# Key norms for the attention output taken from the diagonal of the masked Gram matrix, with the semaphores, transfers and step order that go with it

A Trainium2 kernel in raw Bass, reviewed for correctness before it was run.

## The reference

~~~python
import numpy as np
import jax
import jax.numpy as jnp
def _softmax(x, axis=-1):
    return jax.nn.softmax(x, axis=axis)
def _gelu(x):
    return jax.nn.gelu(x, approximate=True)
def _silu(x):
    return jax.nn.silu(x)
def _sigmoid(x):
    return jax.nn.sigmoid(x)
def _layernorm(x, axis=-1, eps=1e-05):
    m = jnp.mean(x, axis=axis, keepdims=True)
    v = jnp.var(x, axis=axis, keepdims=True)
    return (x - m) / jnp.sqrt(v + eps)
def _scatter_add(tgt, idx, src, axis=0):
    return tgt.at[idx].add(src)
def _segment_sum(src, seg, n):
    return jax.ops.segment_sum(src, seg, n)
kernel_name = 'mk_seq_postln_d1_jaxref_r4_ac0502'
def setup_inputs(seed: int=0):
    np.random.seed(seed)
    _w = jnp.asarray
    def _L0_attn_setup():
        import jax, jax.numpy as jnp
        import numpy as np
        B, L, D, H = (4, 1024, 256, 16)
        LN_EPS = 1e-05
        def _gated_delta_rule(q, k, v, lam, beta, d):
            def step(S, inp):
                k_t, v_t, q_t = inp
                S = lam * S
                u = beta * (v_t - jnp.einsum('kv,k->v', S, k_t))
                S = S + k_t[:, None] * u[None, :]
                o = jnp.einsum('kv,k->v', S, q_t)
                return (S, o)
            def scan_one(k_h, v_h, q_h):
                S0 = jnp.zeros((d, d), dtype=q.dtype)
                _, o = jax.lax.scan(step, S0, (k_h, v_h, q_h))
                return o
            return jax.vmap(scan_one)(k, v, q)
        key = jax.random.key(seed)
        k0, k1 = jax.random.split(key, 2)
        x = jax.random.normal(k0, (B, L, D), dtype=jnp.float32)
        W = jax.random.normal(k1, (D, D), dtype=jnp.float32) / jnp.sqrt(D).astype(jnp.float32)
        ln_gamma = jnp.ones((D,), dtype=jnp.float32)
        ln_beta = jnp.zeros((D,), dtype=jnp.float32)
        eta = jnp.asarray(0.01, dtype=jnp.float32)
        lam_logit = jnp.asarray(np.log(0.99) - np.log(0.01), dtype=jnp.float32)
        return {'x': x, 'W': W, 'ln_gamma': ln_gamma, 'ln_beta': ln_beta, 'eta': eta, 'lam_logit': lam_logit}
    _L0_attn_in = _L0_attn_setup()
    def _L0_ffn_setup():
        import jax, jax.numpy as jnp
        import numpy as np
        DIM = 256
        HIDDEN = 768
        SCALE = 1.0 / 127.0
        def _dequant(w_int, dtype):
            return w_int.astype(dtype) * jnp.asarray(SCALE, dtype)
        key = jax.random.key(seed)
        k_x, k_g, k_u, k_d = jax.random.split(key, 4)
        x = jax.random.normal(k_x, (4, 512, DIM), dtype=jnp.float32)
        w_gate = jax.random.randint(k_g, (HIDDEN, DIM), -127, 128, dtype=jnp.int32)
        w_up = jax.random.randint(k_u, (HIDDEN, DIM), -127, 128, dtype=jnp.int32)
        w_down = jax.random.randint(k_d, (DIM, HIDDEN), -127, 128, dtype=jnp.int32)
        return {'x': x, 'w_gate': w_gate, 'w_up': w_up, 'w_down': w_down}
    _L0_ffn_in = _L0_ffn_setup()
    _d = {'L0_attn_x': _L0_attn_in['x'], 'L0_attn_W': _L0_attn_in['W'], 'L0_attn_ln_gamma': _L0_attn_in['ln_gamma'], 'L0_attn_ln_beta': _L0_attn_in['ln_beta'], 'L0_attn_eta': _L0_attn_in['eta'], 'L0_attn_lam_logit': _L0_attn_in['lam_logit'], 'L0_ffn_w_gate': _L0_ffn_in['w_gate'], 'L0_ffn_w_up': _L0_ffn_in['w_up'], 'L0_ffn_w_down': _L0_ffn_in['w_down']}
    _x0 = _d['L0_attn_x']
    _d['L0_attn_x'] = jax.random.normal(jax.random.fold_in(jax.random.key(seed), 1), (8, 2048, 256), dtype=_x0.dtype)
    del _x0
    return _d
def reference(L0_attn_x, L0_attn_W, L0_attn_ln_gamma, L0_attn_ln_beta, L0_attn_eta, L0_attn_lam_logit, L0_ffn_w_gate, L0_ffn_w_up, L0_ffn_w_down):
    def _L0_attn_ref(x, W, ln_gamma, ln_beta, eta, lam_logit):
        import jax, jax.numpy as jnp
        import numpy as np
        B, L, D, H = (4, 1024, 256, 16)
        LN_EPS = 1e-05
        def _gated_delta_rule(q, k, v, lam, beta, d):
            def step(S, inp):
                k_t, v_t, q_t = inp
                S = lam * S
                u = beta * (v_t - jnp.einsum('kv,k->v', S, k_t))
                S = S + k_t[:, None] * u[None, :]
                o = jnp.einsum('kv,k->v', S, q_t)
                return (S, o)
            def scan_one(k_h, v_h, q_h):
                S0 = jnp.zeros((d, d), dtype=q.dtype)
                _, o = jax.lax.scan(step, S0, (k_h, v_h, q_h))
                return o
            return jax.vmap(scan_one)(k, v, q)
        Bx, Lx, Dx = x.shape
        d = Dx // H
        lam = jax.nn.sigmoid(lam_logit)
        beta = eta * (1.0 - lam) / d
        x_act = jnp.tanh(x)
        static_out = jnp.einsum('bld,ed->ble', x_act, W)
        def to_heads(t):
            return t.reshape(Bx, Lx, H, d).transpose(0, 2, 1, 3).reshape(Bx * H, Lx, d)
        q = to_heads(x_act)
        k = q
        v = to_heads(static_out)
        o = _gated_delta_rule(q, k, v, lam, beta, d)
        o_dyn = o.reshape(Bx, H, Lx, d).transpose(0, 2, 1, 3).reshape(Bx, Lx, Dx)
        y = static_out + o_dyn
        mu = jnp.mean(y, axis=-1, keepdims=True)
        var = jnp.mean(jnp.square(y - mu), axis=-1, keepdims=True)
        return (y - mu) * jax.lax.rsqrt(var + LN_EPS) * ln_gamma + ln_beta
    def _L0_ffn_ref(x, w_gate, w_up, w_down):
        import jax, jax.numpy as jnp
        import numpy as np
        DIM = 256
        HIDDEN = 768
        SCALE = 1.0 / 127.0
        def _dequant(w_int, dtype):
            return w_int.astype(dtype) * jnp.asarray(SCALE, dtype)
        wg = _dequant(w_gate, x.dtype)
        wu = _dequant(w_up, x.dtype)
        wd = _dequant(w_down, x.dtype)
        gate = jnp.einsum('bsd,hd->bsh', x, wg)
        up = jnp.einsum('bsd,hd->bsh', x, wu)
        h = jax.nn.silu(gate) * up
        return jnp.einsum('bsh,dh->bsd', h, wd)
    x = L0_attn_x
    x = _layernorm(x + _L0_attn_ref(x, L0_attn_W, L0_attn_ln_gamma, L0_attn_ln_beta, L0_attn_eta, L0_attn_lam_logit), axis=-1)
    x = _layernorm(x + _L0_ffn_ref(x, L0_ffn_w_gate, L0_ffn_w_up, L0_ffn_w_down), axis=-1)
    return x
_drawn_inputs = setup_inputs
def setup_inputs(seed=0):
    import zlib
    import numpy as np
    out = dict(_drawn_inputs(seed))
    spreads = {'L0_attn_ln_gamma': (1.0, 0.2), 'L0_attn_ln_beta': (0.0, 0.1)}
    factors = {}
    for name, (base, spread) in spreads.items():
        noise = np.random.default_rng([zlib.crc32(name.encode()), seed]).standard_normal(out[name].shape)
        drawn = base * np.exp(spread * noise) if base else spread * noise
        out[name] = jnp.asarray(drawn.astype(out[name].dtype))
    for name, factor in factors.items():
        out[name] = (out[name] * factor).astype(out[name].dtype)
    return out
~~~

## The kernel before

This version passed the check below.

Parts that the change does not touch are left out, as marked.

~~~python
from contextlib import ExitStack
import concourse.bass as bass
from concourse import mybir
F32 = mybir.dt.float32
F16 = mybir.dt.float16
I32 = mybir.dt.int32
ALU = mybir.AluOpType
ACT = mybir.ActivationFunctionType
AX = mybir.AxisListType
P = 128
B, L, D = 8, 2048, 256
H, DH = 16, 16
C = P // B
NW = 4
T = NW * C
NS = L // T
TOK = NW * P
HID = 768
NHT = HID // P
LN_EPS = 1e-5
W_SCALE = 1.0 / 127.0
XS = 2048.0
WS = 1024.0
KS = 4096.0
TS = 256.0
RS = 64.0
SS = 1024.0
HS = 0.25
def build(nc, x, W, ln_gamma, ln_beta, eta, lam_logit, w_gate, w_up, w_down, out):
    ctx = ExitStack()
    with ctx:
        def sb(name, shape, dt=F32):
            return ctx.enter_context(nc.sbuf_tensor(name, shape, dt))
        def sem(name):
            return ctx.enter_context(nc.semaphore(name))
# ... lines 36 to 41 left out
        lnb = sb("lnb", [P, D])
        sc = sb("sc", [P, 8])
        ETA, LOGIT, OML, LAM, BETA, NBETA, BETAS, BETAR = range(8)
        powers = sb("powers", [P, C + 1])
        dcol = sb("dcol", [P, 1])
        kcol = sb("kcol", [P, 1])
        nmask = sb("nmask", [P, C, C])
        mhalf = sb("mhalf", [P, NW])
        by_d = sb("by_d", [P, NW])
        by_16d = sb("by_16d", [P, NW])
        minus = sb("minus", [P, NW])
        eps = sb("eps", [P, NW])
        epsq = sb("epsq", [P, NW])
        xa = sb("xa", [P, NW, D])
        k16 = sb("k16", [P, 2, H, DH, 2, 2], F16)
        nb = sb("nb", [P, 2, NW, H])
        xt = sb("xt", [P, 2, 2, B, C, NW], F16)
        E = [sb(f"e{p}", [P, 2, H, B, C, NW], F16) for p in range(2)]
        gs = sb("gs", [P, H, C, NW])
        gh = sb("gh", [P, C, C, NW])
        xb = sb("xb", [P, 2, H, C, NW], F16)
        tt = sb("tt", [P, C, C, NW])
        tmp = gs[:, 0:C - 1, :, :]
        t16 = sb("t16", [P, 2, C, C, 2, 2], F16)
        tb = sb("tb", [P, 2, H, B, C, 2, 2], F16)
        kb = sb("kb", [P, 2, H, B, DH, 2, 2], F16)
        v = sb("v", [P, 2, NW, D])
        S = sb("S", [P, D])
        S16 = sb("S16", [P, 2, D], F16)
        R = sb("R", [P, D])
        Sp = sb("Sp", [P, D])
        R16 = sb("R16", [P, 2, D], F16)
# ... lines 74 to 95 left out
        hlo = sb("hlo", [P, NHT, TOK], F16)
        pc = ctx.enter_context(nc.psum_tensor("pc", [P, 512], F32))
        pc2 = pc[:, :].rearrange("p (z d) -> p z d", z=2)
        pf = [ctx.enter_context(nc.psum_tensor(f"pf{i}", [P, 512], F32)) for i in range(2)]
        pg = [ctx.enter_context(nc.psum_tensor(f"pg{i}", [P, 512], F32)) for i in range(2)]
        pu = [ctx.enter_context(nc.psum_tensor(f"pu{i}", [P, 512], F32)) for i in range(2)]
        pd = ctx.enter_context(nc.psum_tensor("pd", [P, 512], F32))
        scr_x = nc.dram_tensor("scr_x", [2, 2, P, B, T], F16).ap()
        scr_g = nc.dram_tensor("scr_g", [H, B, C, T], F32).ap()
        scr_t = nc.dram_tensor("scr_t", [2, H, B, C, T], F16).ap()
        PER = dict(
            xin=64, xa=1, xtp=2, xth=2, xt=2,
            sq=1, nr=1, nb=1, k16h=2, k16=2,
            xtd=32, e=128, xb=128, vp=2, v=2,
            gp=4, ga=4, g=4, gd=16, gh=16,
            tf=29, tc=1, t1=1,
            t16h=2, t16=2, td0=16, td1=16, tb0=128, tb1=128, kb0=128, kb1=128,
            kp=4, r1=4, r0=4, rh=4, r=4,
            tp=4, uh=4, u0=4, u=4,
            sl=4, sp=4, s1=4, s0=4, sh=4, s=4,
            y0=4, y1=4, y=4,
            xr=64, xrb=1,
            bs1=4, ba1=4, mm1=1, ve1=1, rs1=1, nm1=1, yn=4, yg=1, res=4,
# ... lines 119 to 121 left out
        SEM = {name: sem("s_" + name) for name in PER}
# ... lines 123 to 128 left out
        s_w = sem("s_w")
        s_hop = sem("s_hop")
        s_pool0 = sem("s_pool0")
        s_c = sem("s_c")
        s_a0 = sem("s_a0")
        s_ps = sem("s_ps")
        s_wt = sem("s_wt")
        def n_of(name, q, k=None):
            k = PER[name] if k is None else k
            if k <= 0:
                q, k = q - 1, k + PER[name]
            return q * PER[name] + k if q >= 0 else 0
        FIRST, LAST = -3, NS + 3
        def x1_of(q):
            return xa if q == NS - 1 else xr
        def live(q):
            return 0 <= q < NS
        def later(q):
            return 1 <= q < NS
        PARTS = [(0, 0), (0, 1), (1, 0), (1, 1)]
# ... lines 149 to 198 left out
        def pe_transpose_keys(pe, q, p, half):
            if half == 0:
                pe.wait_ge(SEM["xa"], n_of("xa", q))
            pe.wait_ge(SEM["v"], n_of("v", q - 1, half + 1))
            for n in range(NW):
                last = pe.transpose(pf[half][:, n * P:(n + 1) * P], xa[:, n, half * P:(half + 1) * P], ident[:, :])
            last.then_inc(SEM["xtp"], 1)
        def pe_transpose_x1(pe, q, p, half):
            if half == 0:
# ... lines 208 to 312 left out
        def dve_rest_high(dve, q, p, w):
# ... lines 314 to 316 left out
            dve.scalar_tensor_tensor(R[:, :], pc[:, 0:D], dcol[:, 0:1], v[:, p, w, :],
                                     ALU.mult, ALU.add).then_inc(SEM["r1"], 1)
        def dve_rest_sum(dve, q, p, w):
            dve.wait_ge(SEM["r1"], n_of("r1", q, w + 1))
            dve.scalar_tensor_tensor(Sp[:, :], pc[:, D:2 * D], dcol[:, 0:1], R[:, :],
                                     ALU.mult, ALU.add).then_inc(SEM["r0"], 1)
        def dve_rest_low(dve, q, p, w):
            dve.wait_ge(SEM["r0"], n_of("r0", q, w + 1))
# ... lines 325 to 331 left out
        def dve_update_low(dve, q, p, w):
            dve.wait_ge(SEM["u0"], n_of("u0", q, w + 1))
            dve.scalar_tensor_tensor(U16[:, w % 2, 1, :], pc[:, D:2 * D], 1.0 / TS, R[:, :], ALU.mult, ALU.add)\
               .then_inc(SEM["u"], 1)
        def dve_state_high(dve, q, p, w):
            dve.wait_ge(SEM["sp"], n_of("sp", q, w + 1))
            dve.wait_ge(SEM["sl"], n_of("sl", q, w + 1))
            dve.scalar_tensor_tensor(Sp[:, :], pc[:, 0:D], sc[:, BETAS:BETAS + 1], S[:, :],
                                     ALU.mult, ALU.add).then_inc(SEM["s1"], 1)
        def dve_state_sum(dve, q, p, w):
            dve.wait_ge(SEM["s1"], n_of("s1", q, w + 1))
            dve.scalar_tensor_tensor(S[:, :], pc[:, D:2 * D], sc[:, BETAS:BETAS + 1], Sp[:, :],
                                     ALU.mult, ALU.add).then_inc(SEM["s0"], 1)
        def dve_state_low(dve, q, p, w):
            dve.wait_ge(SEM["s0"], n_of("s0", q, w + 1))
# ... lines 347 to 351 left out
            dst = xt[:, half].rearrange("p z b i n -> p z (b i) n")
            dve.wait_ge(SEM["xth"], n_of("xth", q, half + 1))
            dve.scalar_tensor_tensor(dst[:, 1], src, KS, dst[:, 0], ALU.mult, ALU.subtract).then_inc(SEM["xt"], 1)
        def dve_scale_keys(dve, q, p, g):
            src = xa[:, 2 * g:2 * g + 2, :].rearrange("p m c -> p c m")
            dst = k16[:, g].rearrange("p h k z m -> p z (h k) m")
            dve.wait_ge(SEM["k16h"], n_of("k16h", q, g + 1))
            dve.scalar_tensor_tensor(dst[:, 1], src, kcol[:, 0:1], dst[:, 0], ALU.mult, ALU.subtract)\
               .then_inc(SEM["k16"], 1)
        def dve_square_sums(dve, q, p):
            dve.wait_ge(SEM["y1"], n_of("y1", q - 2))
            dve.wait_ge(SEM["sq"], n_of("sq", q))
            dve.tensor_reduce(nb[:, p, :, :], xa[:, :, :].rearrange("p n (h k) -> p n h k", h=H),
                              AX.X, ALU.add).then_inc(SEM["nr"], 1)
        def dve_key_norms(dve, q, p):
            dve.wait_ge(SEM["nr"], n_of("nr", q))
            dve.tensor_scalar(nb[:, p, :, :], nb[:, p, :, :], sc[:, BETAR:BETAR + 1], -0.5 / RS,
                              ALU.mult, ALU.add).then_inc(SEM["nb"], 1)
        def dve_mask_gram(dve, q, p):
            dve.wait_ge(SEM["gh"], n_of("gh", q))
            dve.tensor_tensor(gh[:, :, :, :], gh[:, :, :, :],
                              nmask[:, :, :, None].to_broadcast([P, C, C, NW]), ALU.mult)\
               .then_inc(SEM["tf"], 1)
        def dve_gram(dve, q, p, n):
            dve.wait_ge(SEM["ga"], n_of("ga", q, n + 1))
            dve.scalar_tensor_tensor(gs[:, :, :, n], pf[n % 2][:, :].rearrange("p (h z j) -> p z h j", h=H, z=2)[:, 1],
                                     1.0 / (KS * KS), gs[:, :, :, n], ALU.mult, ALU.add).then_inc(SEM["g"], 1)
        def dve_invert_scale(dve, q, p, j):
            m, i = slice(0, j), slice(j + 1, C)
            if j == 1:
                dve.wait_ge(SEM["tc"], n_of("tc", q))
            else:
                dve.wait_ge(SEM["tf"], n_of("tf", q, 2 * j - 1))
            dve.tensor_tensor(tmp[:, m, 0:C - 1 - j, :],
                              tt[:, m, j:j + 1, :].to_broadcast([P, j, C - 1 - j, NW]),
                              gh[:, i, j, :][:, None].to_broadcast([P, j, C - 1 - j, NW]), ALU.mult)\
               .then_inc(SEM["tf"], 1)
        def dve_invert_add(dve, q, p, j):
            m, i = slice(0, j), slice(j + 1, C)
            dve.wait_ge(SEM["tf"], n_of("tf", q, 2 * j))
            dve.tensor_tensor(tt[:, m, i, :], tt[:, m, i, :], tmp[:, m, 0:C - 1 - j, :], ALU.add)\
               .then_inc(SEM["tf"], 1)
        def dve_store_inverse(dve, q, p, g):
            src = tt[:, :, :, 2 * g:2 * g + 2].rearrange("p j i m -> p (j i) m")
# ... lines 396 to 429 left out
        def dve_add_ffn(dve, q, p, n):
            if n % 2 == 0:
                dve.wait_ge(SEM["dn"], n_of("dn", q, n // 2 + 1))
            dve.scalar_tensor_tensor(x1_of(q)[:, n, :], pd[:, (n % 2) * D:(n % 2 + 1) * D], W_SCALE / HS, x1_of(q)[:, n, :],
                                     ALU.mult, ALU.add, accum_out=sm3[:, n:n + 1]).then_inc(SEM["r2"], 1)
        def dve_step(dve, s, p):
            if live(s - 1):
                dve_state_sum(dve, s - 1, 1 - p, 3)
                dve_state_low(dve, s - 1, 1 - p, 3)
                dve_statistics(dve, s - 1, 1 - p, 1)
                dve_statistics(dve, s - 1, 1 - p, 2)
            if live(s + 1):
                dve_scale_keys(dve, s + 1, 1 - p, 0)
            if live(s - 2):
                dve_multiply(dve, s - 2, p, 1)
                dve_multiply(dve, s - 2, p, 2)
            if live(s):
                dve_key_norms(dve, s, p)
                dve_store_inverse(dve, s, p, 1)
            if live(s - 1):
                dve_statistics(dve, s - 1, 1 - p, 3)
            if live(s):
                dve_rest_high(dve, s, p, 0)
            if live(s - 1):
                dve_moments(dve, s - 1, 1 - p)
            if live(s - 2):
                dve_multiply(dve, s - 2, p, 3)
# ... lines 457 to 494 left out
            if live(s + 1):
                dve_scale_keys(dve, s + 1, 1 - p, 1)
            if live(s - 2):
                dve_add_ffn(dve, s - 2, p, 2)
                dve_add_ffn(dve, s - 2, p, 3)
            if live(s):
                dve_rest_high(dve, s, p, 1)
                dve_rest_sum(dve, s, p, 1)
                dve_rest_low(dve, s, p, 1)
            if live(s + 1):
                dve_square_sums(dve, s + 1, 1 - p)
            if live(s):
                dve_update_high(dve, s, p, 1)
                dve_update_low(dve, s, p, 1)
                dve_statistics(dve, s, p, 0)
                dve_state_high(dve, s, p, 1)
                dve_state_sum(dve, s, p, 1)
                dve_state_low(dve, s, p, 1)
            if live(s + 1):
                dve_mask_gram(dve, s + 1, 1 - p)
            if live(s):
# ... lines 516 to 585 left out
        def act_rest(act, q, p, w):
            act.wait_ge(SEM["r1"], n_of("r1", q, w + 1))
            act.activation(R16[:, 0, :], R[:, :], ACT.Copy, scale=RS).then_inc(SEM["rh"], 1)
        def act_update(act, q, p, w):
            act.wait_ge(SEM["tp"], n_of("tp", q, w + 1))
            act.wait_ge(SEM["y0"], n_of("y0", q, w - 1))
            act.activation(U16[:, w % 2, 0, :], pc[:, 0:D], ACT.Copy, scale=1.0 / TS).then_inc(SEM["uh"], 1)
        def act_state(act, q, p, w):
            act.wait_ge(SEM["s1"], n_of("s1", q, w + 1))
            act.activation(S16[:, 0, :], Sp[:, :], ACT.Copy, scale=SS).then_inc(SEM["sh"], 1)
        def act_decay(act, q, p, w):
            act.wait_ge(SEM["s"], n_of("s", q, w))
            act.activation(S[:, :], S[:, :], ACT.Copy, scale=powers[:, C:C + 1]).then_inc(SEM["sl"], 1)
        def act_activate(act, q, p):
            act.wait_ge(SEM["xin"], n_of("xin", q))
            act.activation(xa[:, :, :], xa[:, :, :], ACT.Tanh).then_inc(SEM["xa"], 1)
        def act_square(act, q, p):
            act.wait_ge(SEM["k16"], n_of("k16", q))
            act.wait_ge(SEM["xtp"], n_of("xtp", q))
            act.activation(xa[:, :, :], xa[:, :, :], ACT.Square).then_inc(SEM["sq"], 1)
        def act_transpose_keys(act, q, p, half):
            src = pf[half][:, :].rearrange("p (n t) -> p t n", n=NW)
            dst = xt[:, half].rearrange("p z b i n -> p z (b i) n")
            act.wait_ge(SEM["xtp"], n_of("xtp", q, half + 1))
            if half == 0:
                act.wait_ge(SEM["vp"], n_of("vp", q - 1))
                act.wait_ge(SEM["xtd"], n_of("xtd", q - 1))
            act.activation(dst[:, 0], src, ACT.Copy, scale=KS).then_inc(SEM["xth"], 1)
        def act_scale_keys(act, q, p, g):
            src = xa[:, 2 * g:2 * g + 2, :].rearrange("p m c -> p c m")
            dst = k16[:, g].rearrange("p h k z m -> p z (h k) m")
            if g == 0:
                act.wait_ge(SEM["xa"], n_of("xa", q))
            act.wait_ge(SEM[f"kb{g}"], n_of(f"kb{g}", q - 1))
            act.activation(dst[:, 0], src, ACT.Copy, scale=kcol[:, 0:1]).then_inc(SEM["k16h"], 1)
        def act_static_out(act, q, p, g):
            act.wait_ge(SEM["vp"], n_of("vp", q, g + 1))
# ... lines 623 to 628 left out
        def act_gram(act, q, p, n):
            act.wait_ge(SEM["gp"], n_of("gp", q, n + 1))
            if n == 0:
                act.wait_ge(SEM["gd"], n_of("gd", q - 1))
                act.wait_ge(SEM["tf"], n_of("tf", q - 1))
            act.activation(gs[:, :, :, n], pf[n % 2][:, :].rearrange("p (h z j) -> p z h j", h=H, z=2)[:, 0],
                           ACT.Copy, scale=1.0 / (KS * KS)).then_inc(SEM["ga"], 1)
        def act_mask_gram(act, q, p):
            act.wait_ge(SEM["tf"], n_of("tf", q, 1))
            act.wait_ge(SEM["t16"], n_of("t16", q - 1))
            act.activation(tt[:, :, :, :], gh[:, :, :, :].rearrange("p i j n -> p j i n"), ACT.Copy)\
               .then_inc(SEM["tc"], 1)
        def act_store_inverse(act, q, p, g):
            src = tt[:, :, :, 2 * g:2 * g + 2].rearrange("p j i m -> p (j i) m")
            dst = t16[:, g].rearrange("p j i z m -> p z (j i) m")
            if g == 0:
                act.wait_ge(SEM["tf"], n_of("tf", q))
                act.wait_ge(SEM["t1"], n_of("t1", q))
            act.wait_ge(SEM[f"td{g}"], n_of(f"td{g}", q - 1))
            act.activation(dst[:, 0], src, ACT.Copy, scale=TS).then_inc(SEM["t16h"], 1)
        def act_attention_norm(act, q, p, n):
            if n == 0:
                act.wait_ge(SEM["nm1"], n_of("nm1", q))
            act.activation(v[:, p, n, :], v[:, p, n, :], ACT.Identity, bias=nm1[:, n:n + 1],
                           scale=rs1[:, n:n + 1]).then_inc(SEM["yn"], 1)
        def act_variance(act, q, p, z, n):
            x_, to, nq, va = ((res, v[:, p], nq2, va2), (x1_of(q), v[:, 1 - p], nq3, va3))[z - 2]
            if n == 0:
                act.wait_ge(SEM[f"mq{z}"], n_of(f"mq{z}", q))
                if z == 2 and q == NS - 1:
                    act.wait_ge(SEM["nr"], n_of("nr", q))
                    act.wait_ge(SEM["k16"], n_of("k16", q))
                elif z == 3 and q < NS - 1:
                    act.wait_ge(SEM["res"], n_of("res", q + 1))
            act.activation(to[:, n, :], x_[:, n, :], ACT.Square, bias=nq[:, n:n + 1], scale=1.0 / 16,
                           accum_out=va[:, n:n + 1]).then_inc(SEM[f"va{z}"], 1)
        def act_first_norm(act, q, p, n):
            if n == 0:
                act.wait_ge(SEM["nm2"], n_of("nm2", q))
                if q < NS - 1:
# ... lines 669 to 692 left out
        def act_step(act, s, p):
# ... lines 694 to 727 left out
                act_update(act, s, p, 0)
            if live(s + 1):
                act_gram(act, s + 1, 1 - p, 3)
            if live(s):
                act_state(act, s, p, 0)
            if live(s + 1):
                act_scale_keys(act, s + 1, 1 - p, 1)
            if live(s):
                act_decay(act, s, p, 1)
            if live(s + 1):
                act_square(act, s + 1, 1 - p)
            if live(s - 2):
                act_variance(act, s - 2, p, 3, 0)
            if live(s):
                act_rest(act, s, p, 1)
            if live(s - 2):
                act_variance(act, s - 2, p, 3, 1)
                act_variance(act, s - 2, p, 3, 2)
                act_variance(act, s - 2, p, 3, 3)
            if live(s):
# ... lines 748 to 802 left out
                act_multiply(act, s - 1, 1 - p, 0)
                act_hidden(act, s - 1, 1 - p, 1)
            if live(s):
                act_state(act, s, p, 3)
        def pool_unit_diagonal(pool, q, p):
            pool.wait_ge(SEM["tc"], n_of("tc", q))
            one = powers[:, 0:1, None].to_broadcast([P, C, NW])
            pool.tensor_tensor(tt[:, :, :, :].rearrange("p j i n -> p (j i) n")[:, 0:C * C:C + 1, :],
                               one, one, ALU.mult).then_inc(SEM["t1"], 1)
        def pool_attention_out(pool, q, p, w):
            pool.wait_ge(SEM["u"], n_of("u", q, w + 1))
            if w == 0:
                pool.wait_ge(SEM["nb"], n_of("nb", q))
            pool.wait_ge(SEM["y"], n_of("y", q, w))
            pool.tensor_tensor(bu[:, :], U16[:, w % 2, 0, :], U16[:, w % 2, 1, :], ALU.add)\
                .then_inc(SEM["y0"], 1)
            pool.wait_ge(SEM["y0"], n_of("y0", q, w + 1))
            pool.tensor_tensor(bu[:, :].rearrange("p (h d) -> p h d", h=H),
                               bu[:, :].rearrange("p (h d) -> p h d", h=H),
                               nb[:, p, w, :, None].to_broadcast([P, H, DH]), ALU.mult)\
                .then_inc(SEM["y1"], 1)
            pool.wait_ge(SEM["y1"], n_of("y1", q, w + 1))
            pool.tensor_tensor(v[:, p, w, :], v[:, p, w, :], bu[:, :], ALU.add).then_inc(SEM["y"], 1)
        def pool_mean(pool, q, p, z):
            sm, nq, nm, ready = ((sm2, nq2, nm2, "res"), (sm3, nq3, nm3, "r2"))[z - 2]
            pool.wait_ge(SEM[ready], n_of(ready, q))
            if z == 3 and q == NS - 1:
                pool.wait_ge(SEM["o"], n_of("o", q - 1))
            pool.tensor_tensor(nq[:, :], sm[:, :], by_16d[:, :], ALU.mult).then_inc(SEM[f"mq{z}"], 1)
            pool.tensor_tensor(nm[:, :], sm[:, :], by_d[:, :], ALU.mult).then_inc(SEM[f"mm{z}"], 1)
        def pool_bias(pool, q, p, z):
# ... lines 834 to 838 left out
            if z == 1:
                pool.tensor_tensor(nm[:, :], mv1[:, :, 0], minus[:, :], ALU.mult).then_inc(SEM["mm1"], 1)
            pool.tensor_tensor(rs[:, :], var, epsilon[:, :], ALU.add).then_inc(SEM[f"ve{z}"], 1)
            pool.wait_ge(SEM[f"ve{z}"], n_of(f"ve{z}", q))
            pool.tensor_tensor(rs[:, :], rs[:, :], mhalf[:, :], ALU.pow).then_inc(SEM[f"rs{z}"], 1)
# ... lines 844 to 846 left out
        def pool_attention_norm(pool, q, p):
            pool.wait_ge(SEM["yn"], n_of("yn", q))
            pool.tensor_tensor(v[:, p], v[:, p], gamma[:, None, :].to_broadcast([P, NW, D]), ALU.mult)\
                .then_inc(SEM["yg"], 1)
        def pool_multiply(pool, q, p, t):
            pool.wait_ge(SEM["hh"], n_of("hh", q, t + 1))
            pool.tensor_tensor(hlo[:, t, :], gate[:, t % 2, :], hhi[:, t, :], ALU.subtract).then_inc(SEM["hl"], 1)
        def pool_step(pool, s, p):
            if live(s - 1):
                pool_attention_out(pool, s - 1, 1 - p, 0)
            if live(s - 3):
                pool_bias(pool, s - 3, 1 - p, 3)
            if live(s - 1):
                pool_attention_out(pool, s - 1, 1 - p, 1)
            if live(s):
                pool_unit_diagonal(pool, s, p)
            if live(s - 2):
                pool_bias(pool, s - 2, p, 2)
            if live(s - 1):
                pool_attention_out(pool, s - 1, 1 - p, 2)
            if live(s - 2):
                pool_multiply(pool, s - 2, p, 0)
            if live(s - 1):
                pool_attention_out(pool, s - 1, 1 - p, 3)
            if live(s - 2):
                pool_multiply(pool, s - 2, p, 1)
                pool_multiply(pool, s - 2, p, 2)
            if live(s - 1):
# ... lines 875 to 879 left out
            if live(s - 1):
                pool_attention_norm(pool, s - 1, 1 - p)
            if live(s - 2):
                pool_mean(pool, s - 2, p, 3)
            if live(s - 1):
                pool_mean(pool, s - 1, 1 - p, 2)
        def sp_load_x(sp, q, p):
            sp.wait_ge(SEM["xtp"], n_of("xtp", q - 1))
            sp.sem_inc(s_hop, 1)
            sp.wait_ge(SEM["nr"], n_of("nr", q - 1))
            for n in range(NW):
                sp.dma_start(xa[:, n, :], x[:, q * T + n * C:q * T + (n + 1) * C, :]).then_inc(SEM["xin"], 16)
        def sp_store_keys(sp, q, p, half):
            sp.wait_ge(SEM["xt"], n_of("xt", q, half + 1))
            sp.sem_inc(s_hop, 1)
            if half == 0:
                sp.wait_ge(SEM["e"], n_of("e", q - 1))
                sp.sem_inc(s_hop, 1)
                sp.wait_ge(SEM["xb"], n_of("xb", q - 1))
            sp.dma_start(scr_x[:, half].rearrange("z p b t -> p z (b t)"),
                         xt[:, half].rearrange("p z b i n -> p z (b i n)")).then_inc(SEM["xtd"], 16)
        def sp_spread_keys(sp, q, p):
            if q == 1:
                sp.wait_ge(s_pool0, 11)
                sp.sem_inc(s_hop, 1)
            src = scr_x.rearrange("z f (h k) b t -> k (z f h) b t", k=DH)
            sp.wait_ge(SEM["xtd"], n_of("xtd", q))
            sp.sem_inc(s_hop, 1)
            sp.wait_ge(SEM["kp"], n_of("kp", q - 2))
            for b in range(B):
                sp.dma_start(E[p][DH * b:DH * (b + 1), :, :, b].rearrange("k z h i n -> k (z h) (i n)"),
                             src[:, :, b, :]).then_inc(SEM["e"], 16)
        def sp_spread_packed_keys(sp, q, p):
            src = scr_x.rearrange("z f (h k) b t -> k (z f h) b t", k=DH)
            sp.wait_ge(SEM["gp"], n_of("gp", q - 1))
            sp.sem_inc(s_hop, 1)
            sp.wait_ge(SEM["xtd"], n_of("xtd", q))
            for b in range(B):
                sp.dma_start(xb[DH * b:DH * (b + 1)].rearrange("k z h i n -> k (z h) (i n)"),
                             src[:, :, b, :]).then_inc(SEM["xb"], 16)
        def sp_store_gram(sp, q, p):
            sp.wait_ge(SEM["g"], n_of("g", q))
            sp.sem_inc(s_hop, 1)
            sp.wait_ge(SEM["gh"], n_of("gh", q - 1))
            sp.dma_start(scr_g.rearrange("h b i t -> (b i) h t"),
                         gs[:, :, :, :].rearrange("p h j n -> p h (j n)")).then_inc(SEM["gd"], 16)
        def sp_load_gram(sp, q, p):
            sp.wait_ge(SEM["gd"], n_of("gd", q))
            sp.sem_inc(s_hop, 1)
            sp.wait_ge(SEM["tf"], n_of("tf", q - 1))
            sp.dma_start(gh[:, :, :, :].rearrange("p i j n -> p (i j n)"),
                         scr_g.rearrange("h b i t -> (h b) (i t)")).then_inc(SEM["gh"], 16)
        def sp_store_inverse(sp, q, p, g):
            sp.wait_ge(SEM["t16"], n_of("t16", q, g + 1))
            sp.sem_inc(s_hop, 1)
            sp.wait_ge(SEM[f"tb{g}"], n_of(f"tb{g}", q - 1))
            sp.dma_start(scr_t[g].rearrange("h b j t -> (h b) (j t)"),
                         t16[:, g].rearrange("p j i z m -> p (j i z m)")).then_inc(SEM[f"td{g}"], 16)
        def sp_load_inverse(sp, q, p, g):
            if q == 0:
                sp.wait_ge(s_pool0, 14)
                sp.sem_inc(s_hop, 1)
            sp.wait_ge(SEM[f"td{g}"], n_of(f"td{g}", q))
            sp.sem_inc(s_hop, 1)
            sp.wait_ge(SEM["tp"], n_of("tp", q - 1, 2 * g + 2))
            for b in range(B):
                sp.dma_start(tb[C * b:C * (b + 1), g, :, b].rearrange("j h i z m -> j h (i z m)"),
                             scr_t[g, :, b].rearrange("h j t -> j h t")).then_inc(SEM[f"tb{g}"], 16)
        def sp_load_kb(sp, q, p, g):
            if q == 0:
                sp.wait_ge(s_pool0, 14)
                sp.sem_inc(s_hop, 1)
            sp.wait_ge(SEM["k16"], n_of("k16", q, g + 1))
            sp.sem_inc(s_hop, 1)
            sp.wait_ge(SEM["sp"], n_of("sp", q - 1, 2 * g + 2))
            for b in range(B):
                rows = slice(C * b, C * (b + 1))
                sp.dma_start(kb[rows, g, :, b].rearrange("i h k z m -> i h (k z m)"),
                             k16[rows, g].rearrange("i h k z m -> i h (k z m)")).then_inc(SEM[f"kb{g}"], 16)
        def sp_load_residual(sp, q, p):
            if q == 0:
                sp.wait_ge(s_ps, NJ)
                sp.sem_inc(s_hop, 1)
            sp.wait_ge(SEM["x1"], n_of("x1", q - 1))
            for n in range(NW):
                sp.dma_start(res[:, n, :], x[:, q * T + n * C:q * T + (n + 1) * C, :]).then_inc(SEM["xr"], 16)
        def sp_store_out(sp, q, p):
            for n in range(NW):
                sp.wait_ge(SEM["o"], n_of("o", q, n + 1))
                if n == 0:
                    sp.sem_inc(s_hop, 1)
                    sp.wait_ge(SEM["out"], n_of("out", q - 1))
                sp.dma_start(out[:, q * T + n * C:q * T + (n + 1) * C, :], x1_of(q)[:, n, :]).then_inc(SEM["out"], 16)
        def sp_step(sp, s, p):
            if live(s + 1):
                sp_load_kb(sp, s + 1, 1 - p, 0)
            if later(s + 2):
                sp_store_keys(sp, s + 2, p, 0)
                sp_store_keys(sp, s + 2, p, 1)
                sp_spread_packed_keys(sp, s + 2, p)
                sp_spread_keys(sp, s + 2, p)
            if live(s + 1):
                sp_store_inverse(sp, s + 1, 1 - p, 0)
            if live(s):
                sp_load_residual(sp, s, p)
            if live(s + 1):
                sp_store_inverse(sp, s + 1, 1 - p, 1)
                sp_load_inverse(sp, s + 1, 1 - p, 0)
                sp_load_kb(sp, s + 1, 1 - p, 1)
            if live(s + 2):
                sp_store_gram(sp, s + 2, p)
                sp_load_gram(sp, s + 2, p)
            if live(s + 1):
                sp_load_inverse(sp, s + 1, 1 - p, 1)
            if later(s + 3):
                sp_load_x(sp, s + 3, 1 - p)
            if live(s - 1):
                sp_store_out(sp, s - 1, 1 - p)
        def all_steps(eng, step):
            for s in range(FIRST, LAST):
                step(eng, s, s % 2)
        as_u32 = lambda a: a.bitcast(mybir.dt.uint32)
        rpowers = gate[:, 1, 0:C]
        step_of = gate[:, 1, C:2 * C]
        ctmp = gate[:, 1, 2 * C:4 * C].rearrange("p (a c) -> p a c", a=2)
# ... lines 1005 to 1012 left out
        jobs = []
        for dst, src in ((wg_t, wg32), (wu_t, wu32)):
            for half in range(2):
                for t0 in range(0, NHT, 2):
                    jobs.append(([src[:, t0 + a, half * P:(half + 1) * P] for a in range(2)],
                                 dst[:, half, t0 * P:(t0 + 2) * P]))
        for t in range(NHT):
            jobs.append(([wd32[a][:, t * P:(t + 1) * P] for a in range(2)], wd_t[:, t, :]))
        NJ = len(jobs)
        N_SETUP = 1 + 8 + 2 * C + 7 + 1 + (C - 1)
        @block.sync
        def _(eng):
            bc = lambda a, n: a.rearrange("(o n) -> o n", o=1).to_broadcast([P, n])
            sp_load_x(eng, 0, 0)
            eng.dma_start(sc[:, ETA:ETA + 1], eta.to_broadcast([P, 1])).then_inc(s_ldc, 16)
            eng.dma_start(sc[:, LOGIT:LOGIT + 1], lam_logit.to_broadcast([P, 1])).then_inc(s_ldc, 16)
            eng.dma_start(w_nat, W.rearrange("(a p) d -> p a d", p=P)).then_inc(s_ldw, 16)
            eng.dma_start(wg_nat, w_gate.rearrange("(t p) d -> p t d", p=P)).then_inc(s_ldn, 16)
            eng.dma_start(wu_nat, w_up.rearrange("(t p) d -> p t d", p=P)).then_inc(s_ldn, 16)
# ... lines 1032 to 1043 left out
        def _(eng):
# ... lines 1045 to 1061 left out
            eng.wait_ge(s_pool0, 14)
            eng.wait_ge(s_c, N_SETUP)
            eng.wait_ge(s_ldb, 32)
            all_steps(eng, pool_step)
        @block.scalar
        def _(eng):
            eng.wait_ge(s_ldc, 32)
            eng.activation(sc[:, OML:OML + 1], sc[:, LOGIT:LOGIT + 1], ACT.Sigmoid, scale=-1.0).then_inc(s_a0, 1)
            act_activate(eng, 0, 0)
            act_transpose_keys(eng, 0, 0, 0)
            act_transpose_keys(eng, 0, 0, 1)
            for j, (_, dst) in enumerate(jobs):
                eng.wait_ge(s_ps, j + 1)
                eng.activation(dst, ps[j % 2], ACT.Copy).then_inc(s_wt, 1)
            eng.wait_ge(s_c, N_SETUP)
            all_steps(eng, act_step)
        @block.vector
        def _(eng):
            n = [0]
            def link(ins):
                n[0] += 1
                ins.then_inc(s_c, 1)
                eng.wait_ge(s_c, n[0])
            eng.wait_ge(s_pool0, 2)
            eng.wait_ge(s_a0, 1)
            link(eng.tensor_scalar(sc[:, LAM:LAM + 1], sc[:, OML:OML + 1], -1.0, 1.0, ALU.mult, ALU.add))
            link(eng.tensor_tensor(sc[:, BETA:BETA + 1], sc[:, ETA:ETA + 1], sc[:, OML:OML + 1], ALU.mult))
            link(eng.tensor_scalar(sc[:, BETA:BETA + 1], sc[:, BETA:BETA + 1], 1.0 / DH, None, ALU.mult))
            link(eng.tensor_scalar(sc[:, NBETA:NBETA + 1], sc[:, BETA:BETA + 1], -1.0, None, ALU.mult))
            link(eng.tensor_scalar(sc[:, BETAS:BETAS + 1], sc[:, BETA:BETA + 1], 1.0 / (KS * RS), None, ALU.mult))
            link(eng.tensor_scalar(sc[:, BETAR:BETAR + 1], sc[:, BETA:BETA + 1], 0.5 / RS, None, ALU.mult))
            link(eng.memset(powers[:, 0:1], 1.0))
            link(eng.memset(S16[:, :, :], 0.0))
            dve_transpose_keys(eng, 0, 0, 0)
            dve_transpose_keys(eng, 0, 0, 1)
            for m in range(C):
                link(eng.tensor_scalar(powers[:, m + 1:m + 2], powers[:, m:m + 1], sc[:, LAM:LAM + 1], None,
                                       ALU.mult))
            link(eng.memset(nmask[:, :, :], 0.0))
            flat = nmask[:, :, :].rearrange("p i j -> p (i j)")
            for d in range(1, C):
                link(eng.tensor_scalar(flat[:, C * d:C * C:C + 1],
                                       powers[:, d:d + 1].to_broadcast([P, C - d]),
                                       sc[:, NBETA:NBETA + 1], None, ALU.mult))
            eng.wait_ge(s_ldn, 64)
            for nat, w32 in ((wg_nat, wg32), (wu_nat, wu32), (wd_nat[0], wd32[0]), (wd_nat[1], wd32[1])):
                eng.tensor_copy(w32, nat).then_inc(s_cast, 1)
            eng.wait_ge(s_wps, 1)
            w_ps = pu[0][:, :].rearrange("p (a d) -> p a d", a=2)
            link(eng.tensor_scalar(w_t[:, :, 0, :], w_ps, WS, None, ALU.mult))
            eng.scalar_tensor_tensor(w_t[:, :, 1, :], w_ps, WS, w_t[:, :, 0, :], ALU.mult, ALU.subtract)\
               .then_inc(s_w, 1)
            for m in range(C):
                link(eng.tensor_copy(rpowers[:, m:m + 1], powers[:, C - 1 - m:C - m]))
            link(eng.tensor_reduce(step_of[:, :], ident[:, :].rearrange("p (b i) -> p i b", b=B), AX.X, ALU.add))
            link(eng.tensor_tensor(ctmp[:, 0, :], step_of[:, :], powers[:, 1:C + 1], ALU.mult))
            link(eng.tensor_tensor(ctmp[:, 1, :], step_of[:, :], rpowers[:, :], ALU.mult))
            link(eng.tensor_reduce(dcol[:, :], ctmp[:, 0, :], AX.X, ALU.add))
            link(eng.tensor_scalar(dcol[:, :], dcol[:, :], -1.0 / (KS * SS), None, ALU.mult))
            link(eng.tensor_reduce(kcol[:, :], ctmp[:, 1, :], AX.X, ALU.add))
            link(eng.tensor_scalar(kcol[:, :], kcol[:, :], KS, None, ALU.mult))
            assert n[0] == N_SETUP
            eng.wait_ge(s_ldb, 32)
            all_steps(eng, dve_step)
# ... lines 1126 to 1146 left out
_INS = ['L0_attn_x', 'L0_attn_W', 'L0_attn_ln_gamma', 'L0_attn_ln_beta', 'L0_attn_eta', 'L0_attn_lam_logit',
        'L0_ffn_w_gate', 'L0_ffn_w_up', 'L0_ffn_w_down']
def kernel(**inputs):
# ... lines 1150 to 1154 left out
    for name in _INS:
# ... lines 1156 to 1159 left out
        args.append(nc.dram_tensor(name, a.shape, mybir.dt.from_np(a.dtype), kind="ExternalInput").ap())
    args.append(nc.dram_tensor("y_out", (B, L, D), F32, kind="ExternalOutput").ap())
# ... lines 1162 to 1165 left out
~~~

## The change

The squared key norms that scale the attention output already sit on the diagonal of the Gram matrix, so the separate square on ScalarE and the reduction on VectorE are dropped. The mask keeps the diagonal with a factor of one. GpSimd turns it into the scaled norms `nd`, and two small DMAs through `scr_n` move them from the (head, batch) layout to the (batch, step) layout of `nb`. Since `xa` is no longer squared in place, the next load of x can start once the keys are transposed and scaled, and it moves ahead of the Gram load.

~~~diff
--- before.py
+++ after.py
@@ -53,15 +53,16 @@
         eps = sb("eps", [P, NW])
         epsq = sb("epsq", [P, NW])
         xa = sb("xa", [P, NW, D])
         k16 = sb("k16", [P, 2, H, DH, 2, 2], F16)
-        nb = sb("nb", [P, 2, NW, H])
+        nb = sb("nb", [P, 4, H, NW])
         xt = sb("xt", [P, 2, 2, B, C, NW], F16)
         E = [sb(f"e{p}", [P, 2, H, B, C, NW], F16) for p in range(2)]
         gs = sb("gs", [P, H, C, NW])
         gh = sb("gh", [P, C, C, NW])
         xb = sb("xb", [P, 2, H, C, NW], F16)
         tt = sb("tt", [P, C, C, NW])
+        nd = sb("nd", [P, C, NW])
         tmp = gs[:, 0:C - 1, :, :]
         t16 = sb("t16", [P, 2, C, C, 2, 2], F16)
         tb = sb("tb", [P, 2, H, B, C, 2, 2], F16)
         kb = sb("kb", [P, 2, H, B, DH, 2, 2], F16)
@@ -101,12 +102,13 @@
         pu = [ctx.enter_context(nc.psum_tensor(f"pu{i}", [P, 512], F32)) for i in range(2)]
         pd = ctx.enter_context(nc.psum_tensor("pd", [P, 512], F32))
         scr_x = nc.dram_tensor("scr_x", [2, 2, P, B, T], F16).ap()
         scr_g = nc.dram_tensor("scr_g", [H, B, C, T], F32).ap()
+        scr_n = nc.dram_tensor("scr_n", [H, B, C, NW], F32).ap()
         scr_t = nc.dram_tensor("scr_t", [2, H, B, C, T], F16).ap()
         PER = dict(
             xin=64, xa=1, xtp=2, xth=2, xt=2,
-            sq=1, nr=1, nb=1, k16h=2, k16=2,
+            nd=1, kd=16, nb=16, k16h=2, k16=2,
             xtd=32, e=128, xb=128, vp=2, v=2,
             gp=4, ga=4, g=4, gd=16, gh=16,
             tf=29, tc=1, t1=1,
             t16h=2, t16=2, td0=16, td1=16, tb0=128, tb1=128, kb0=128, kb1=128,
@@ -357,17 +359,8 @@
             dst = k16[:, g].rearrange("p h k z m -> p z (h k) m")
             dve.wait_ge(SEM["k16h"], n_of("k16h", q, g + 1))
             dve.scalar_tensor_tensor(dst[:, 1], src, kcol[:, 0:1], dst[:, 0], ALU.mult, ALU.subtract)\
                .then_inc(SEM["k16"], 1)
-        def dve_square_sums(dve, q, p):
-            dve.wait_ge(SEM["y1"], n_of("y1", q - 2))
-            dve.wait_ge(SEM["sq"], n_of("sq", q))
-            dve.tensor_reduce(nb[:, p, :, :], xa[:, :, :].rearrange("p n (h k) -> p n h k", h=H),
-                              AX.X, ALU.add).then_inc(SEM["nr"], 1)
-        def dve_key_norms(dve, q, p):
-            dve.wait_ge(SEM["nr"], n_of("nr", q))
-            dve.tensor_scalar(nb[:, p, :, :], nb[:, p, :, :], sc[:, BETAR:BETAR + 1], -0.5 / RS,
-                              ALU.mult, ALU.add).then_inc(SEM["nb"], 1)
         def dve_mask_gram(dve, q, p):
             dve.wait_ge(SEM["gh"], n_of("gh", q))
             dve.tensor_tensor(gh[:, :, :, :], gh[:, :, :, :],
                               nmask[:, :, :, None].to_broadcast([P, C, C, NW]), ALU.mult)\
@@ -443,9 +436,8 @@
             if live(s - 2):
                 dve_multiply(dve, s - 2, p, 1)
                 dve_multiply(dve, s - 2, p, 2)
             if live(s):
-                dve_key_norms(dve, s, p)
                 dve_store_inverse(dve, s, p, 1)
             if live(s - 1):
                 dve_statistics(dve, s - 1, 1 - p, 3)
             if live(s):
@@ -500,11 +492,8 @@
             if live(s):
                 dve_rest_high(dve, s, p, 1)
                 dve_rest_sum(dve, s, p, 1)
                 dve_rest_low(dve, s, p, 1)
-            if live(s + 1):
-                dve_square_sums(dve, s + 1, 1 - p)
-            if live(s):
                 dve_update_high(dve, s, p, 1)
                 dve_update_low(dve, s, p, 1)
                 dve_statistics(dve, s, p, 0)
                 dve_state_high(dve, s, p, 1)
@@ -598,12 +587,8 @@
             act.activation(S[:, :], S[:, :], ACT.Copy, scale=powers[:, C:C + 1]).then_inc(SEM["sl"], 1)
         def act_activate(act, q, p):
             act.wait_ge(SEM["xin"], n_of("xin", q))
             act.activation(xa[:, :, :], xa[:, :, :], ACT.Tanh).then_inc(SEM["xa"], 1)
-        def act_square(act, q, p):
-            act.wait_ge(SEM["k16"], n_of("k16", q))
-            act.wait_ge(SEM["xtp"], n_of("xtp", q))
-            act.activation(xa[:, :, :], xa[:, :, :], ACT.Square).then_inc(SEM["sq"], 1)
         def act_transpose_keys(act, q, p, half):
             src = pf[half][:, :].rearrange("p (n t) -> p t n", n=NW)
             dst = xt[:, half].rearrange("p z b i n -> p z (b i) n")
             act.wait_ge(SEM["xtp"], n_of("xtp", q, half + 1))
@@ -655,9 +640,9 @@
             x_, to, nq, va = ((res, v[:, p], nq2, va2), (x1_of(q), v[:, 1 - p], nq3, va3))[z - 2]
             if n == 0:
                 act.wait_ge(SEM[f"mq{z}"], n_of(f"mq{z}", q))
                 if z == 2 and q == NS - 1:
-                    act.wait_ge(SEM["nr"], n_of("nr", q))
+                    act.wait_ge(SEM["xtp"], n_of("xtp", q))
                     act.wait_ge(SEM["k16"], n_of("k16", q))
                 elif z == 3 and q < NS - 1:
                     act.wait_ge(SEM["res"], n_of("res", q + 1))
             act.activation(to[:, n, :], x_[:, n, :], ACT.Square, bias=nq[:, n:n + 1], scale=1.0 / 16,
@@ -733,10 +718,8 @@
             if live(s + 1):
                 act_scale_keys(act, s + 1, 1 - p, 1)
             if live(s):
                 act_decay(act, s, p, 1)
-            if live(s + 1):
-                act_square(act, s + 1, 1 - p)
             if live(s - 2):
                 act_variance(act, s - 2, p, 3, 0)
             if live(s):
                 act_rest(act, s, p, 1)
@@ -808,8 +791,13 @@
             pool.wait_ge(SEM["tc"], n_of("tc", q))
             one = powers[:, 0:1, None].to_broadcast([P, C, NW])
             pool.tensor_tensor(tt[:, :, :, :].rearrange("p j i n -> p (j i) n")[:, 0:C * C:C + 1, :],
                                one, one, ALU.mult).then_inc(SEM["t1"], 1)
+        def pool_key_norms(pool, q, p):
+            pool.wait_ge(SEM["tf"], n_of("tf", q, 1))
+            pool.wait_ge(SEM["kd"], n_of("kd", q - 1))
+            pool.tensor_scalar(nd[:, :, :], gh[:, :, :, :].rearrange("p i j n -> p (i j) n")[:, 0:C * C:C + 1, :],
+                               sc[:, BETAR:BETAR + 1], -0.5 / RS, ALU.mult, ALU.add).then_inc(SEM["nd"], 1)
         def pool_attention_out(pool, q, p, w):
             pool.wait_ge(SEM["u"], n_of("u", q, w + 1))
             if w == 0:
                 pool.wait_ge(SEM["nb"], n_of("nb", q))
@@ -818,9 +806,9 @@
                 .then_inc(SEM["y0"], 1)
             pool.wait_ge(SEM["y0"], n_of("y0", q, w + 1))
             pool.tensor_tensor(bu[:, :].rearrange("p (h d) -> p h d", h=H),
                                bu[:, :].rearrange("p (h d) -> p h d", h=H),
-                               nb[:, p, w, :, None].to_broadcast([P, H, DH]), ALU.mult)\
+                               nb[:, q % 4, :, w, None].to_broadcast([P, H, DH]), ALU.mult)\
                 .then_inc(SEM["y1"], 1)
             pool.wait_ge(SEM["y1"], n_of("y1", q, w + 1))
             pool.tensor_tensor(v[:, p, w, :], v[:, p, w, :], bu[:, :], ALU.add).then_inc(SEM["y"], 1)
         def pool_mean(pool, q, p, z):
@@ -858,11 +846,13 @@
                 pool_bias(pool, s - 3, 1 - p, 3)
             if live(s - 1):
                 pool_attention_out(pool, s - 1, 1 - p, 1)
             if live(s):
+                pool_key_norms(pool, s, p)
+            if live(s - 2):
+                pool_bias(pool, s - 2, p, 2)
+            if live(s):
                 pool_unit_diagonal(pool, s, p)
-            if live(s - 2):
-                pool_bias(pool, s - 2, p, 2)
             if live(s - 1):
                 pool_attention_out(pool, s - 1, 1 - p, 2)
             if live(s - 2):
                 pool_multiply(pool, s - 2, p, 0)
@@ -885,9 +875,9 @@
                 pool_mean(pool, s - 1, 1 - p, 2)
         def sp_load_x(sp, q, p):
             sp.wait_ge(SEM["xtp"], n_of("xtp", q - 1))
             sp.sem_inc(s_hop, 1)
-            sp.wait_ge(SEM["nr"], n_of("nr", q - 1))
+            sp.wait_ge(SEM["k16"], n_of("k16", q - 1))
             for n in range(NW):
                 sp.dma_start(xa[:, n, :], x[:, q * T + n * C:q * T + (n + 1) * C, :]).then_inc(SEM["xin"], 16)
         def sp_store_keys(sp, q, p, half):
             sp.wait_ge(SEM["xt"], n_of("xt", q, half + 1))
@@ -926,10 +916,23 @@
         def sp_load_gram(sp, q, p):
             sp.wait_ge(SEM["gd"], n_of("gd", q))
             sp.sem_inc(s_hop, 1)
             sp.wait_ge(SEM["tf"], n_of("tf", q - 1))
+            sp.sem_inc(s_hop, 1)
+            sp.wait_ge(SEM["nd"], n_of("nd", q - 1))
             sp.dma_start(gh[:, :, :, :].rearrange("p i j n -> p (i j n)"),
                          scr_g.rearrange("h b i t -> (h b) (i t)")).then_inc(SEM["gh"], 16)
+        def sp_store_norms(sp, q, p):
+            sp.wait_ge(SEM["nd"], n_of("nd", q))
+            sp.sem_inc(s_hop, 1)
+            sp.wait_ge(SEM["nb"], n_of("nb", q - 1))
+            sp.dma_start(scr_n.rearrange("h b i n -> (h b) (i n)"), nd[:, :, :].rearrange("p i n -> p (i n)"))\
+              .then_inc(SEM["kd"], 16)
+        def sp_load_norms(sp, q, p):
+            sp.wait_ge(SEM["kd"], n_of("kd", q))
+            sp.sem_inc(s_hop, 1)
+            sp.wait_ge(SEM["y1"], n_of("y1", q - 4))
+            sp.dma_start(nb[:, q % 4], scr_n.rearrange("h b i n -> (b i) h n")).then_inc(SEM["nb"], 16)
         def sp_store_inverse(sp, q, p, g):
             sp.wait_ge(SEM["t16"], n_of("t16", q, g + 1))
             sp.sem_inc(s_hop, 1)
             sp.wait_ge(SEM[f"tb{g}"], n_of(f"tb{g}", q - 1))
@@ -971,12 +974,16 @@
                     sp.wait_ge(SEM["out"], n_of("out", q - 1))
                 sp.dma_start(out[:, q * T + n * C:q * T + (n + 1) * C, :], x1_of(q)[:, n, :]).then_inc(SEM["out"], 16)
         def sp_step(sp, s, p):
             if live(s + 1):
+                sp_store_norms(sp, s + 1, 1 - p)
                 sp_load_kb(sp, s + 1, 1 - p, 0)
             if later(s + 2):
                 sp_store_keys(sp, s + 2, p, 0)
                 sp_store_keys(sp, s + 2, p, 1)
+            if live(s + 1):
+                sp_load_norms(sp, s + 1, 1 - p)
+            if later(s + 2):
                 sp_spread_packed_keys(sp, s + 2, p)
                 sp_spread_keys(sp, s + 2, p)
             if live(s + 1):
                 sp_store_inverse(sp, s + 1, 1 - p, 0)
@@ -987,13 +994,14 @@
                 sp_load_inverse(sp, s + 1, 1 - p, 0)
                 sp_load_kb(sp, s + 1, 1 - p, 1)
             if live(s + 2):
                 sp_store_gram(sp, s + 2, p)
-                sp_load_gram(sp, s + 2, p)
-            if live(s + 1):
-                sp_load_inverse(sp, s + 1, 1 - p, 1)
             if later(s + 3):
                 sp_load_x(sp, s + 3, 1 - p)
+            if live(s + 2):
+                sp_load_gram(sp, s + 2, p)
+            if live(s + 1):
+                sp_load_inverse(sp, s + 1, 1 - p, 1)
             if live(s - 1):
                 sp_store_out(sp, s - 1, 1 - p)
         def all_steps(eng, step):
             for s in range(FIRST, LAST):
@@ -1018,9 +1026,9 @@
                                  dst[:, half, t0 * P:(t0 + 2) * P]))
         for t in range(NHT):
             jobs.append(([wd32[a][:, t * P:(t + 1) * P] for a in range(2)], wd_t[:, t, :]))
         NJ = len(jobs)
-        N_SETUP = 1 + 8 + 2 * C + 7 + 1 + (C - 1)
+        N_SETUP = 1 + 8 + 2 * C + 7 + 2 + (C - 1)
         @block.sync
         def _(eng):
             bc = lambda a, n: a.rearrange("(o n) -> o n", o=1).to_broadcast([P, n])
             sp_load_x(eng, 0, 0)
@@ -1098,8 +1106,9 @@
                 link(eng.tensor_scalar(powers[:, m + 1:m + 2], powers[:, m:m + 1], sc[:, LAM:LAM + 1], None,
                                        ALU.mult))
             link(eng.memset(nmask[:, :, :], 0.0))
             flat = nmask[:, :, :].rearrange("p i j -> p (i j)")
+            link(eng.memset(flat[:, 0:C * C:C + 1], 1.0))
             for d in range(1, C):
                 link(eng.tensor_scalar(flat[:, C * d:C * C:C + 1],
                                        powers[:, d:d + 1].to_broadcast([P, C - d]),
                                        sc[:, NBETA:NBETA + 1], None, ALU.mult))
~~~

## The check

The check is the build for the chip, then a run in the instruction-level simulator with its race detector on. The run must end, and the outputs must be finite and agree with the reference within bounds. The ways it can end:

A. it passes
B. a data race: two accesses to the same memory (SBUF, PSUM or DRAM) that nothing orders, a PSUM bank conflict among them
C. a semaphore race: a wait that different increments can meet, or an increment or clear that is not ordered with a wait and can change what the wait sees
D. deadlock or hang: instructions wait on each other for ever, whether the build finds the cycle, the simulator stops, or the run times out
E. NaN or inf turns up in an output or on the way
F. wrong values: finite, but they differ from the reference by more than the check allows
G. a read of memory that was never written or still holds another tile's data, or an access out of bounds
H. the build refuses the kernel: no space, an operand or instruction that the hardware rules do not allow, or a check of the builder such as low-precision accumulation
I. the chip stops the program with an error

## The review, before the run

**Deadlock through the new order (least trusted).**
- `sp_store_norms(s+1)` now heads SP step s and waits for `nd(s+1)`. Pool makes that in its step s+1, after `pool_attention_out(s, 0)`, `pool_bias(s-2, 3)` and `pool_attention_out(s, 1)`.
- Those need `u(s, 2)`, `va3(s-2)` and `nb(s)`. The first two come from engine step s, and `nb(s)` is loaded in SP step s-1. `tf(s+1, 1)` needs `gh(s+1)`, also SP step s-1. No cycle.
- `sp_load_x(s+3)` now precedes `sp_load_gram(s+2)` and `sp_load_inverse(s+1, 1)`, so `k16(s+2)` must need neither. ACT scales group 1 right after `act_state(s+1, 0)`. DVE does it before `dve_rest_high(s+1, 1)` and before `dve_mask_gram(s+2)`. Its wait on `kb1(s+1)` is met by a load earlier in SP step s. `tb1(s+1)` is first needed at w=2.
- First trip, s=-2: `store_gram(0)`, `load_x(1)` on `k16(0)`, `load_gram(0)`. DVE scales the keys of window 0 before it masks them, so this runs.
- Pool now runs `pool_bias(s-2, 2)` before `pool_unit_diagonal(s)`. This would hang only if ACT put `act_store_inverse(s, 0)`, which waits for `t1`, before `act_variance(s-2, 2)`. That part of `act_step` is not shown. The inverse needs all 29 `tf` increments, while the variance needs only `mq2`, which is ready early, and it must precede the first norm that feeds `act_multiply(s-2, 0)` at the end of that ACT step. The safe order is much the likelier one.

**Races.**
- `xa`: the remaining readers are the PE transposes (`xtp`), ACT scaling (`k16h`, implied by `k16`) and DVE scaling (`k16`). `sp_load_x` waits for `xtp` and `k16` of q-1. The last window, where `x1_of` is `xa`, waits for both in `act_variance`.
- `gh`: Pool reads it after `tf(q, 1)`, and DVE does not write it again. The next load waits for `tf(q-1)` and the added `nd(q-1)`.
- `nd`: `pool_key_norms` waits for `kd(q-1)`, and the store waits for `nd(q)`.
- `scr_n`: the store waits for `nb(q-1)` and the load for `kd(q)`.
- `nb`: there are four slots; the load of q waits for `y1(q-4)`, after the last read of that slot.
- `tt`: the diagonal now first receives a norm from `act_mask_gram`, then 1 from Pool after `tc`. Inversion touches `tt[m, j]` with m<j and `gh[i, j]` with i>j, never the diagonal. `act_store_inverse` waits for `t1`.

**Counts.**
- `nd=1`, `kd=16`, `nb=16` match one instruction and one DMA each per window. Only one transfer is in flight on `kd` and on `nb`. `tf` stays 1 + 2·14 = 29.
- Setup links are 8+16+1+1+15+1+16+7 = 65, and `N_SETUP` is 1+8+32+7+2+15 = 65. `n_of` returns 0 for negative windows.

**Layout and values.**
- `0:C*C:C+1` gives 16 elements, so Pool reads [128, 16, 4], the shape of `nd`.
- `gh` partitions are (h b), the row order in which `nd` is stored. The load `(b i) h n` merges b (stride 64) with i (stride 4), giving [128, 16, 4] for `nb[:, q % 4]`.
- `nb[:, q % 4, :, w, None]` picks chunk w per head. All bytes are written before they are read.
- The subdiagonal writes start at 16d and miss the diagonal ones. The Gram is already divided by KS², so the diagonal is the plain squared norm. In `nb`, β (about 6e-6) multiplies that norm beside a dominant −0.5/RS, so split-fp16 rounding is invisible.

**Build.** `nb` grows by 512 bytes per partition and `nd` adds 256. SBUF is well filled and some declarations are hidden, so space is a small risk. `tensor_scalar` on GpSimd touches only SBUF, with one pointer scalar and one immediate, the form DVE used before. The semaphore count is unchanged, with two removed and two added. PSUM use is untouched.

Chances: A 82%, B 4%, C 1%, D 6%, E 1%, F 2%, G 1%, H 3%, I 0%.

Forecast: A

## The result

The version passed the check. It also gave the right result on a Trainium2 chip.

## Which parts matter

Each of these was run through the same check:

- the change without its part at lines 930 to 979 (from `sp.dma_start(gh[:, :, :, :].rearrange("p i j n -> p (i j n)"),`) of the kernel before: deadlocked ("DeadlockException: Deadlock detected! / simulate(): machine quiescent with 43 timeline(s) still parked — deadlock: /   core 0 I-11032: parked on SemWait { wait: SyncWait { sync_type: semaphore, id: 148, ant_name: Some("s_y"), wait_mode: sem_ge_imm, wait_value: Some(1), wait_reg: None }, receive_overhead_ns: 11 }")

## Why

**The new route closes a ring, and each link has its wait.** For window q, `pool_key_norms` waits for `tf(q, 1)`, writes `nd` and raises `nd(q)`. `sp_store_norms` waits for `nd(q)` and raises `kd(q)`. `sp_load_norms` waits for `kd(q)` and raises `nb(q)`. `pool_attention_out` waits for `nb(q)` at w=0. The counts are 1, 16 and 16 per window, as in `nd=1, kd=16, nb=16`.

**The run with a part left out shows that this route is needed.** The part at lines 930 to 979 covers the added `nd` wait in `sp_load_gram`, the bodies of `sp_store_norms` and `sp_load_norms`, and their calls in `sp_step`. Without them nothing raises `nb`.
- The waiter is Pool step 1, in its first call `pool_attention_out(pool, s - 1, 1 - p, 0)`, at `pool.wait_ge(SEM["nb"], n_of("nb", q))` with value 16. The holder would be the DMA in `sp_load_norms` for window 0, in SP step -1, which no longer exists.
- Pool never reaches its first `then_inc(SEM["y"], 1)`, so `s_y` stays at 0 and a wait for 1 parks for ever, as the message says. Which instruction holds that wait is not printed.

**Step order.** `sp_store_norms(s+1)` heads SP step s and waits for Pool step s+1. Pool first passes `pool_attention_out(s, 0)` there, which needs `nb(s)`, and `pool_key_norms(s+1)` needs `gh(s+1)`. Both are loaded in SP step s-1, earlier in the same queue. Putting `sp_store_norms` for a window ahead of that window's `sp_load_gram` would close a cycle: the SP waiter would stand before its own holder (not run).

**Reuse.** The explicit waits are sound, and several are also implied by the ring. `nd(q)` comes after Pool has passed the wait for `nb(q-1)`, and `nb(q-1)` implies `kd(q-1)`. That already protects `nd` and `scr_n`. The added `nd` wait in `sp_load_gram` repeats one that `sp_store_norms` makes at the head of the same SP step. Dropping that `nd` wait in `sp_load_gram`, the `kd` wait in `pool_key_norms` or the `nb` wait in `sp_store_norms`, one of them alone, should change nothing (not run). The `nd` wait in `sp_store_norms` has to stay, because the store reads `nd`.

**The earlier load of x.** `xa` is read by the PE transposes and by both scaling passes. `sp.wait_ge(SEM["k16"], n_of("k16", q - 1))` covers both groups, and `k16` comes after `k16h`. Waiting for `k16h` only would leave DVE's last read unordered against the DMA (not run). In the last window, where `x1_of` is `xa`, `act_variance` waits for `xtp` and `k16`.

**Mask and setup.** The subdiagonal writes start at `C * d`, so the diagonal ones survive. Inversion uses `tt[m, j]` with m<j and `gh[i, j]` with i>j. Pool restores the ones in `tt` after `tc`, and `act_store_inverse` waits for `t1`. The setup links add up to 65, as does `N_SETUP`. A forgotten raise would trip `assert n[0] == N_SETUP` (not run).

**What the evidence does not settle.** The pass says little about the values in `nb`. With eta 0.01 and 1 − lam 0.01, beta is 6.25e-6. A head has 16 squares of at most 1, so the norm moves the factor by at most 1e-4 of itself. A wrong window or step in `nb` could hide below the bounds, which are not printed (not run). The layout rests on reading `(h b)` rows in and `(b i) h n` out.

## On a chip

This version also gave the right result on a Trainium2 chip, which is one result under one timing. The Trainium skill's page "DMA: Bandwidth & Descriptors" says that nothing but a completion semaphore orders a DMA that reads what an earlier DMA wrote. The code waits for `kd` between the store to `scr_n` and the load from it, so that hazard does not depend on luck.

## The review in hindsight

The forecast was right. The deciding step was to place `nd(s+1)`, `nb(s)` and `gh(s+1)` by step and find that the last two are loaded in SP step s-1, "No cycle."

The doubt about `pool_bias(s-2, 2)` before `pool_unit_diagonal(s)` was left open because that part of `act_step` is not shown. The pass settles it in the direction that the review held the likelier.

There are two small omissions. The waits that the race section names are sound, but it does not say that some are redundant. The `nd` wait in `sp_load_gram` repeats the one at the head of the same SP step, and the ring already covers `scr_n` and `nd`.

The review also saw that beta is tiny "beside a dominant −0.5/RS" and used this only to dismiss rounding. The same number means that a wrong layout of `nb` could pass too, so its layout walk was the only support for those values.

## What to carry to other kernels

When a value is sent by a new route through another engine and a DRAM scratch, write the route as a ring of waits and place each producer and consumer by step in its engine's queue. The run without the SP transfers shows that leaving out the store and the load of the route stops the kernel, with the reported wait on a semaphore further down the chain. For DRAM scratch, put the first DMA's full completion count before the DMA that reads it back, as the skill's DMA page asks.
